# A change to a kernel

A Trainium2 kernel in Tile. Each change is traced through the code before it is run; then its result is given, and at the end why.

## The kernel

This version passes the check below.

~~~python
import math
import concourse.bass as bass
import concourse.tile as tile
from concourse import mybir, bass_isa
from concourse.masks import make_identity
F32 = mybir.dt.float32
F16 = mybir.dt.float16
I32 = mybir.dt.int32
AF = mybir.ActivationFunctionType
ALU = mybir.AluOpType
AX = mybir.AxisListType
PSUM = bass.MemoryType.PSUM
P = 128
D = 256
S = 1024
NT = S // P
H = 16
HD = 64
NPAIR = H // 2
E = 8
HID = 128
MH = 512
EPS = 1e-5
CX = 4.0
CXA = 0.125
CQK = 2.0
AQK = CXA * CQK
CV = 256.0
AV = CXA * CV
CWO = 32.0
CW1 = 32.0
CG = 16.0
CW2 = 32.0
NOSYNC = mybir.DependencyInfo(mybir.DependencyClass.NoSync, mybir.DependencyReason.DATA)
ORDER = (8, 0, 1, 2, 3, 4, 5, 6, 7)
BC = 0
KEEP = 1
SPL = 1
OD = 4
TQ = 0
BXF = 1
BWQ = 1
QG = 'sync'
QO = 'sync'
JL = 0.3
BX = 2
AHEAD = 1
KW = 8
FILL = 0.75
JOBS = (0.35, 0.35, 0.35, 0.1)
BLD = 2
BU = 2
BGB = 4
BH = 1
BAT = 2
PR = (0, 200, 50)
XP = 1
AP_ = 1
SY = 3
OY = 0
MY = 0
GELU_C = 0.044715
PN = 1
RB = 1
BWO = 1
HACT = (1,)
BPT = 3
BPK = 4
LT = 1
LV = 3
NV = 3
LM = 6
CM = 256.0
class Job:
    def __init__(self, prep, burst, second, after=None, dep=None):
        self.prep, self.burst, self.second = prep, burst, second
        self.after, self.dep, self.done = after, dep, False
class Kernel:
    def __init__(self, tc, a, nb):
        self.tc, self.nc, self.a, self.nb = tc, tc.nc, a, nb
        self.n = 0
        self.fill, self.owed = [], 0.0
        self.jobs, self.job_owed, self.runner, self.idle = [], 0.0, self.run_jobs(), True
        self.behind = None
        self.before, self.since, self.in_gelu = {}, {}, False
        self.held, self.kept = {}, []
        self.paced = []
    def tile(self, pool, shape, dt, tag, **kw):
        self.n += 1
        return pool.tile(shape, dt, tag=tag, name=f"{tag}_{self.n}", **kw)
    def S_(self):
        return self.tile(self.psS, [P, 1024], F32, "S")[:]
    def F_(self):
        return self.tile(self.psF, [P, 512], F32, "F")
    def run(self):
        tc = self.tc
        with tc.tile_pool(name="const", bufs=1) as self.cp, \
             tc.tile_pool(name="main", bufs=1) as self.mp, \
             tc.tile_pool(name="dram", bufs=1, space=bass.MemoryType.DRAM) as self.dp, \
             tc.tile_pool(name="psS", bufs=2, space=PSUM) as self.psS, \
             tc.tile_pool(name="psA", bufs=1, space=PSUM) as self.psA, \
             tc.tile_pool(name="psF", bufs=3, space=PSUM) as self.psF:
            self.x1d = [self.tile(self.dp, [S, D], F32, f"x1d{b}") for b in range(self.nb)]
            self.gd = self.tile(self.dp, [2 * self.nb, E, S], F32, "gd")
            self.av = self.tile(self.psA, [P, 512], F32, "av")
            self.xa, self.h, self.ln1, self.unbiased = {}, {}, {}, []
            with tc.tile_pool(name="setup", bufs=3) as self.sp:
                x0 = {i: self.load_x(0, i) for i in range(2)}
                ffn, rest = self.setup_ffn(), self.setup_attention()
                next(ffn)
                self.fronts = [self.front(b, x0 if b == 0 else None) for b in range(min(self.nb, 3))]
                self.jobs += self.fronts[0]
                for _ in self.jobs[0].prep:
                    pass
                self.finish(ffn)
                if AHEAD and self.nb > 1:
                    self.jobs += self.fronts[1]
                self.finish_jobs(self.fronts[0])
                self.finish(rest)
                self.add_bo()
            with tc.tile_pool(name="att", bufs=1) as self.ap:
                self.attention()
                self.drain()
                self.finish_jobs(self.jobs[:])
                self.finish_jobs(self.last)
    def push(self, rank, g):
        at = len(self.fill)
        while at and self.fill[at - 1][0] > rank:
            at -= 1
        self.fill.insert(at, (rank, g))
        return g
    def pump(self, budget, job_budget):
        self.owed += budget
        while self.owed > 0 and self.fill:
            self.step()
        self.owed = min(self.owed, 1.0)
        self.job_owed += job_budget
        while self.job_owed > 0 and not (self.idle and not self.jobs):
            self.job_step()
        self.job_owed = min(self.job_owed, 1.0)
    def step(self):
        item = self.fill[0]
        c = next(item[1], None)
        if c is None:
            self.fill.remove(item)
        else:
            self.owed -= c
    def job_step(self):
        self.job_owed -= next(self.runner)
    def run_jobs(self):
        last = None
        def prep_next():
            if self.jobs and (self.jobs[0].dep is None or self.jobs[0].dep.done):
                next(self.jobs[0].prep, None)
        def end():
            nonlocal last
            if last is not None:
                for c in last.after() if last.after else ():
                    yield c
                last.done = True
                last = None
        while True:
            if not self.jobs or (self.jobs[0].dep and not self.jobs[0].dep.done):
                yield from end()
            while not self.jobs:
                self.idle = True
                yield 0
            self.idle = False
            job = self.jobs.pop(0)
            for _ in job.prep:
                pass
            hp = self.tile(self.mp, [P, 2, E + 1, 512], F16, "hp", bufs=BH)
            for c in job.burst(hp):
                yield c
            yield from end()
            for t in range(4):
                for c in job.second(t, hp):
                    for _ in range(max(1, round(c * PN))):
                        prep_next()
                    yield c
            last = job
    def late(self, i, name):
        if name is not None:
            self.tc.add_manual_dep(i.ins, name, NOSYNC, reason="order")
    def tabled(self, out, in_, func, **kw):
        i = self.nc.scalar.activation(out, in_, func, **kw).ins
        gelu = func == AF.Gelu
        if gelu != self.in_gelu:
            self.before, self.since, self.in_gelu = self.since, {}, gelu
        for name in [self.since["last"]] if func != AF.Tanh and "last" in self.since else self.before.values():
            self.tc.add_manual_dep(i, name, NOSYNC, reason="table order")
        self.since[i.name if func == AF.Tanh else "last"] = i.name
    def drain(self, g=None):
        while self.fill and (g is None or any(x[1] is g for x in self.fill)):
            self.step()
    def finish_jobs(self, jobs):
        while not all(j.done for j in jobs):
            self.job_step()
    def finish(self, g):
        for _ in g:
            pass
    def split_w(self, src, scale, col, name, width):
        nc = self.nc
        C = src.shape[1]
        if name is None:
            hi = self.tile(self.sp, [P, C, width], F16, "sph", bufs=2)
            lo = self.tile(self.sp, [P, C, width], F16, "spl", bufs=2)
        else:
            hi = self.cp.tile([P, C, width], F16, tag=name + "h", name=name + "h")
            lo = self.cp.tile([P, C, width], F16, tag=name + "l", name=name + "l")
        eng = nc.gpsimd if C > 1 and width > E and SPL else nc.vector
        def go():
            for c in range(C):
                x = src[:, c, :]
                if col is None and eng is nc.vector:
                    nc.scalar.mul(hi[:, c, :], x, scale)
                    eng.scalar_tensor_tensor(lo[:, c, :], x, scale, hi[:, c, :], ALU.mult, ALU.subtract)
                else:
                    i = (eng.tensor_scalar(x, x, scale, None, ALU.mult) if col is None else
                         eng.tensor_scalar(x, x, col[:, c:c + 1], scale, ALU.mult, ALU.mult))
                    if eng is nc.vector:
                        self.late(i, self.held.get("router"))
                    nc.scalar.copy(hi[:, c, :], x)
                    eng.tensor_tensor(lo[:, c, :], x, hi[:, c, :], ALU.subtract)
                yield 0
        return hi, lo, go()
    def split_to(self, src, scale, col, dram, at):
        C, width = src.shape[1:]
        hi, lo, g = self.split_w(src, scale, col, None, width)
        yield from g
        for i, t in enumerate((hi, lo)):
            self.nc.sync.dma_start(dram[i, :, at:at + C * width].rearrange("p (c n) -> p c n", c=C), t[:])
    def split_now(self, *args):
        hi, lo, g = self.split_w(*args)
        for _ in g:
            pass
        return hi, lo
    def cols(self, ap, n, name):
        t = self.cp.tile([P, n], F32, tag=name, name=name)
        self.nc.sync.dma_start(t[:], ap.rearrange("(c p) -> p c", p=P), allow_slow_non_contiguous=True)
        return t
    def load_w(self, ap, c, width):
        t = self.tile(self.sp, [P, c, width], F32, "wload")
        self.nc.sync.dma_start(t[:], ap.rearrange("(c p) n -> p c n", p=P))
        return t
    def bias_cols(self, w, bcol, scale, base, name):
        nc = self.nc
        n = base.shape[1]
        out = self.cp.tile([P, n], F32, tag=name, name=name)
        ps = self.av[:, :P]
        for i in range(n):
            for kc in range(2):
                m = nc.tensor.matmul(ps[:, i:i + 1], w[:, kc, i * P:(i + 1) * P], bcol[:, kc:kc + 1],
                                     start=(kc == 0), stop=(kc == 1))
                if kc == 0:
                    self.late(m, self.held["gates"])
        nc.vector.tensor_tensor(out[:], ps[:, :n], base[:], ALU.add)
        nc.vector.tensor_scalar(out[:], out[:], scale, None, ALU.mult)
        return out
    def row_bcast(self, ap, n, name):
        t = self.cp.tile([P, n], F32, tag=name, name=name)
        self.nc.sync.dma_start(t[:], ap.rearrange("(o n) -> o n", o=1).broadcast_to([P, n]))
        return t
    def setup_ffn(self):
        nc, a, cp = self.nc, self.a, self.cp
        self.ident = cp.tile([P, P], F32, tag="ident", name="ident")
        make_identity(nc, self.ident[:])
        gw = self.tile(self.sp, [P, 2, E], F32, "gwl", bufs=1)
        nc.sync.dma_start(gw[:], a["gW"].rearrange("(c p) n -> p c n", p=P))
        self.rs = self.row_bcast(a["rs"], 1, "rs")
        self.mhalf = cp.tile([P, 4, 2], F32, tag="mhalf", name="mhalf")
        nc.gpsimd.memset(self.mhalf[:], -0.5)
        wf = self.tile(self.sp, [P, E + 1, 512], F32, "wf", bufs=1)
        for kc in range(2):
            nc.sync.dma_start(wf[:, :E, kc * HID:(kc + 1) * HID],
                              a["W1f"][:, kc * P:(kc + 1) * P, :].rearrange("e p h -> p e h"))
            nc.sync.dma_start(wf[:, E, kc * HID:(kc + 1) * HID], a["Ws1"][kc * P:(kc + 1) * P, :])
        self.b1 = cp.tile([P, E + 1], F32, tag="b1f", name="b1f")
        nc.sync.dma_start(self.b1[:, :E], a["b1f"].rearrange("e p -> p e"), allow_slow_non_contiguous=True)
        nc.sync.dma_start(self.b1[:, E:], a["bs1"].rearrange("(p o) -> p o", o=1), allow_slow_non_contiguous=True)
        nc.sync.dma_start(wf[:, :E, 2 * HID:], a["W2f"].rearrange("e p n -> p e n"))
        nc.sync.dma_start(wf[:, E, 2 * HID:], a["Ws2"])
        b2 = self.tile(self.sp, [E + 1, 1, D], F32, "b2f", bufs=1)
        nc.sync.dma_start(b2[:E, 0, :], a["b2f"])
        nc.sync.dma_start(b2[E:E + 1, 0, :], a["bs2"].rearrange("(o n) -> o n", o=1))
        self.gw = self.split_now(gw, CW1, None, "gw", E)
        self.rank = cp.tile([P, E, 4], F32, tag="rank", name="rank")
        nc.gpsimd.iota(self.rank[:], [[-1, E], [0, 4]], base=E, channel_multiplier=0,
                       allow_small_or_imprecise_dtypes=True)
        self.gt3 = cp.tile([P, S], F16, tag="gt3", name="gt3")
        self.b23 = cp.tile([P, D], F16, tag="b23", name="b23")
        nc.gpsimd.memset(self.gt3[:], 0.0)
        nc.gpsimd.memset(self.b23[:], 0.0)
        for r in (0, 64):
            nc.gpsimd.memset(self.gt3[r:r + E + 1, :], CG)
        yield 0
        self.wfs = cp.tile([P, E + 1, 2, 512], F16, tag="wfs", name="wfs")
        for e in range(E + 1):
            self.late(nc.scalar.mul(self.wfs[:, e, 0, :], wf[:, e, :], CW1), self.held["hi"])
            nc.vector.scalar_tensor_tensor(self.wfs[:, e, 1, :], wf[:, e, :], CW1, self.wfs[:, e, 0, :],
                                           ALU.mult, ALU.subtract)
        b2h = self.b23[:E + 1]
        nc.scalar.mul(b2h, b2[:, 0, :], CW2)
        nc.scalar.mul(self.b23[32:32 + E + 1], b2[:, 0, :], CW2)
        nc.vector.scalar_tensor_tensor(self.b23[64:64 + E + 1], b2[:, 0, :], CW2, b2h, ALU.mult, ALU.subtract)
    def setup_attention(self):
        nc, a, cp = self.nc, self.a, self.cp
        self.mk = cp.tile([P, 2, P], F16, tag="mk", name="mk")
        nc.gpsimd.memset(self.mk[:], 0.0)
        nc.gpsimd.memset(self.mk[0:1, 0, P - 1:P], -999.0)
        nc.gpsimd.memset(self.mk[0:1, 1, 0:1], 1.0)
        self.low = []
        for j in range(2):
            t = cp.tile([P, 2, S], F16, tag=f"low{j}", name=f"low{j}")
            r = 64 - 64 * j
            nc.gpsimd.memset(t[r:r + 64], 0.0)
            nc.gpsimd.memset(t[r:r + 1, 1, :], CM)
            nc.sync.dma_start(t[r + 1:r + 2, 1, S - P:], self.mk[0:1, 0, :])
            nc.sync.dma_start(t[r + 1:r + 2, 0, 0:P], self.mk[0:1, 1, :])
            self.low.append(t)
        self.V = []
        for i in range(NV):
            t = cp.tile([P, NT, 2, 129], F16, tag=f"V{i}", name=f"V{i}")
            nc.gpsimd.memset(t[:, :, :, 64:65], 1.0)
            self.V.append(t)
        yield 0
        self.wqd = self.tile(self.dp, [NPAIR, P, 3, 2, 2, P], F16, "wqd")
        self.bqkv = []
        for i, n in enumerate("qkv"):
            s = self.cols(a[f"ln{n}_s"], 2, f"ln{n}s")
            bc = self.cols(a[f"ln{n}_b"], 2, f"ln{n}b")
            base = self.cols(a[f"b{n}"], NPAIR, f"b{n}base")
            w = self.load_w(a[f"W{n}"], 2, H * HD)
            bias = self.bias_cols(w, bc, AQK if i < 2 else AV, base, f"bias{n}")
            yield 0
            hi, lo, g = self.split_w(w, CQK if i < 2 else CV, s, None, H * HD)
            yield from g
            for l, t in enumerate((hi, lo)):
                for kc in range(2):
                    nc.sync.dma_start(self.wqd[:, :, i, l, kc].rearrange("c p n -> p c n"),
                                      t[:, kc].rearrange("p (c n) -> p c n", c=NPAIR))
            self.bqkv.append(bias)
        self.wod = self.tile(self.dp, [2, P, 8 * D], F16, "wod")
        w = self.load_w(a["Wo"], 8, D)
        self.bo = self.row_bcast(a["bo"], D, "bo")
        bv = self.tile(self.sp, [P, NPAIR, P], F32, "bvb", bufs=1)
        nc.vector.tensor_copy(bv[:], self.bqkv[2][:].unsqueeze(2).to_broadcast([P, NPAIR, P]))
        ps = self.av[:, :D]
        for c in range(NPAIR):
            nc.tensor.matmul(ps, bv[:, c, :], w[:, c, :], start=(c == 0), stop=(c == NPAIR - 1))
        nc.vector.scalar_tensor_tensor(self.bo[:], ps, 1.0 / AV, self.bo[:], ALU.mult, ALU.add)
        yield from self.split_to(w, CWO, None, self.wod, 0)
        s = self.cols(a["lnm_s"], 2, "lnms")
        bc = self.cols(a["lnm_b"], 2, "lnmb")
        base = self.cols(a["b1"], 4, "b1base")
        w = self.load_w(a["W1"], 2, MH)
        self.mb1 = self.bias_cols(w, bc, 1.0, base, "mb1")
        hi, lo, g = self.split_w(w, CW1, s, "mw1", MH)
        yield from g
        self.mw1 = hi, lo
        w = self.load_w(a["W2"], 4, D)
        hi, lo, g = self.split_w(w, CW2, None, "mw2", D)
        yield from g
        self.mw2 = hi, lo
        self.mb2 = self.row_bcast(a["b2"], D, "mb2")
    def stats(self, x, mv, r, nb, twice=False):
        nc = self.nc
        for t in range(4):
            st = self.tile(self.mp, [P, 6], F32, "bst", bufs=2)
            nc.vector.bn_stats(st[:], x[:, t, :])
            nc.vector.bn_aggr(mv[:, t, :], st[:])
            if t % 2:
                yield 0
        k = 2 if twice else 1
        v = self.tile(self.mp, [P, 4, 2], F32, "var", bufs=2)[:, :, :k]
        c = 1.0 if twice else CX
        nc.gpsimd.tensor_scalar(v[:, :, 0], mv[:, :, 1], EPS, 1.0 / c ** 2, ALU.add, ALU.mult)
        if twice:
            nc.gpsimd.tensor_scalar(v[:, :, 1], mv[:, :, 1], (1.0 + EPS) / CXA ** 2, EPS ** 2 / CXA ** 2,
                                    ALU.mult, ALU.add)
        nc.gpsimd.tensor_tensor(r[:, :, :k], v, self.mhalf[:, :, :k], ALU.pow)
        nb = nb[:, :, :k]
        nc.gpsimd.tensor_tensor(nb, r[:, :, :k], mv[:, :, 0:1].to_broadcast([P, 4, k]), ALU.mult)
        nc.gpsimd.tensor_scalar(nb, nb, -1.0, 0.0, ALU.mult, ALU.add)
        yield 0
    def ln_tiles(self, name, bufs=2):
        return [self.tile(self.mp, [P, 4, 2], F32, name + n, bufs=bufs) for n in ("mv", "r", "nb")]
    def transposed(self, x, r, nb, xt, dma):
        nc = self.nc
        for g in range(0, 4, 2):
            xn = self.tile(self.mp, [P, 2, D], F32, "ld", bufs=BLD)
            for t in range(2):
                i = g + t
                nc.scalar.activation(xn[:, t, :], x[:, i, :], AF.Identity, bias=nb[:, i:i + 1], scale=r[:, i:i + 1])
            if dma:
                st = self.tile(self.mp, [P, 2, 2, D], F16, "xs", bufs=2)
                nc.scalar.copy(st[:, :, 0], xn[:])
                (nc.gpsimd if XP else nc.vector).tensor_tensor(st[:, :, 1], xn[:], st[:, :, 0], ALU.subtract)
                nc.sync.dma_start_transpose(xt[:, g:g + 2].rearrange("p t i c -> p (t i) c"),
                                            st[:].rearrange("p t i c -> p (t i c)"))
            else:
                ps = self.S_()[:, :512]
                pv = ps.rearrange("p (t k c) -> p t k c", t=2, k=2)
                for t in range(2):
                    for kc in range(2):
                        nc.tensor.transpose(pv[:, t, kc, :], xn[:, t, kc * P:(kc + 1) * P], self.ident[:])
                hi = nc.scalar.copy(xt[:, g:g + 2, 0:2, :], pv)
                lo = nc.vector.tensor_tensor(xt[:, g:g + 2, 2:4, :], pv, xt[:, g:g + 2, 0:2, :], ALU.subtract)
                if "lo" not in self.held and g:
                    self.held["hi"], self.held["lo"] = hi.ins.name, lo.ins.name
            yield 0
    def half_tile(self):
        return self.tile(self.mp, [P, 4, 4, P], F16, "xF", bufs=BXF)
    def mm(self, *args, start, **kw):
        i = self.nc.tensor.matmul(*args, start=start, **kw).ins
        if start and self.behind is not None:
            self.tc.add_manual_dep(i, self.behind, NOSYNC, reason="pace")
    def mm3(self, out, wh, wl, xh, xl, first=True, last=True):
        mm = self.mm
        mm(out, wh, xh, start=first, stop=False)
        mm(out, wh, xl, start=False, stop=False)
        mm(out, wl, xh, start=False, stop=last)
    def router(self, xt, slot, half, burst):
        nc, wk = self.nc, self.mp
        gh, gl = self.gw
        n = 4
        ps = self.S_() if burst else self.F_()
        for t in range(n):
            o = ps[:, t * E:(t + 1) * E]
            for kc in range(2):
                self.mm3(o, xt[:, t, kc, :], xt[:, t, 2 + kc, :], gh[:, kc, :], gl[:, kc, :],
                         first=(kc == 0), last=(kc == 1))
        scratch = self.av[:, 260:].rearrange("p (a b) -> p a b", b=4)
        def psum(i, k=E):
            return scratch[:, i:i + k].rearrange("p e t -> p t e")
        def sbuf(tag, k=E):
            return self.tile(wk, [P, k, n], F32, tag)[:].rearrange("p e t -> p t e")
        rank = self.rank[:].rearrange("p e t -> p t e")
        sc, eq, nxt, f, den, wt, g0 = psum(0), psum(8), psum(16), psum(24, 1), psum(25, 1), psum(26, 2), psum(32)
        self.tabled(sc, ps[:, :n * E].rearrange("p (t e) -> p t e", e=E), AF.Exp, scale=-1.0 / (CX * CW1))
        nc.vector.tensor_scalar(sc, sc, 1.0, None, ALU.add)
        nc.vector.reciprocal(sc, sc)
        nc.vector.tensor_scalar(sc, sc, self.rs[:], None, ALU.mult)
        yield 0
        tops = sbuf("tops", 2)
        ones = []
        cur = sc
        for i in range(2):
            nc.vector.tensor_reduce(tops[:, :, i:i + 1], cur, AX.X, ALU.max)
            nc.vector.tensor_tensor(eq, cur, tops[:, :, i:i + 1].to_broadcast([P, n, E]), ALU.is_equal)
            nc.vector.tensor_tensor(eq, eq, rank, ALU.mult)
            nc.vector.tensor_reduce(f, eq, AX.X, ALU.max)
            oh = sbuf(f"oh{i}")
            nc.vector.tensor_tensor(oh, rank, f.to_broadcast([P, n, E]), ALU.is_equal)
            ones.append(oh)
            if i == 0:
                nc.vector.scalar_tensor_tensor(nxt, oh, -1e30, sc, ALU.mult, ALU.add)
                cur = nxt
            yield 0
        nc.vector.tensor_reduce(den, tops, AX.X, ALU.add)
        nc.vector.reciprocal(den, den)
        nc.vector.tensor_scalar(den, den, CG, None, ALU.mult)
        nc.vector.tensor_tensor(wt, tops, den.to_broadcast([P, n, 2]), ALU.mult)
        g = sbuf("gates")
        nc.vector.tensor_tensor(g0, ones[0], wt[:, :, 0:1].to_broadcast([P, n, E]), ALU.mult)
        nc.vector.tensor_tensor(g, ones[1], wt[:, :, 1:2].to_broadcast([P, n, E]), ALU.mult)
        nc.vector.tensor_tensor(g, g, g0, ALU.add)
        yield 0
        gt = self.tile(wk, [E, 512], F32, "ld", bufs=BLD)
        ps = self.S_() if burst else self.F_()
        for t in range(4):
            last = nc.tensor.transpose(ps[:E, t * P:(t + 1) * P], g[:, t, :], self.ident[:])
        self.held.setdefault("gates", last.ins.name)
        o = slice(half * 512, half * 512 + 512)
        gp = ps[:E, :512]
        nc.scalar.copy(gt[:], gp)
        getattr(nc, QO).dma_start(self.gd[slot, :, o], gt[:])
        nc.scalar.copy(self.gt3[:E, o], gp)
        nc.scalar.copy(self.gt3[64:64 + E, o], gp)
        last = nc.vector.tensor_tensor(self.gt3[32:32 + E, o], gp, self.gt3[:E, o], ALU.subtract)
        self.held.setdefault("router", last.ins.name)
        yield 0
    def ffn(self, x, slot, half, burst, after, dep=None):
        nc, wk = self.nc, self.mp
        mm = self.mm
        xt = None
        def prep():
            nonlocal xt
            mv, r, nb = self.ln_tiles("f")
            yield from self.stats(x(), mv, r, nb)
            xt = self.half_tile()
            yield from self.transposed(x(), r[:, :, 0], nb[:, :, 0], xt, not burst)
            yield from self.router(xt, slot, half, burst)
        def burst(hp):
            hs = slice(half * 512, half * 512 + 512)
            for i, e in enumerate(ORDER):
                ps = self.F_()
                for kc in range(2):
                    ks = slice(kc * HID, (kc + 1) * HID)
                    self.mm3(ps[:].rearrange("p (t c) -> p t c", t=4), self.wfs[:, e, 0, ks], self.wfs[:, e, 1, ks],
                             xt[:, :, kc, :], xt[:, :, 2 + kc, :], first=(kc == 0), last=(kc == 1))
                u = ps[:]
                self.tabled(u, u, AF.Gelu, bias=self.b1[:, e:e + 1], scale=1.0 / (CX * CW1))
                if e == E:
                    nc.scalar.mul(hp[:, 0, e], u, CG)
                    nc.vector.scalar_tensor_tensor(hp[:, 1, e], u, CG, hp[:, 0, e], ALU.mult, ALU.subtract)
                    continue
                gb = self.tile(wk, [P, 512], F32, "gb", bufs=BGB)
                getattr(nc, QG).dma_start(gb[:], self.gd[slot, e, hs].unsqueeze(0).broadcast_to([P, 512]))
                nc.vector.tensor_tensor(u, u, gb[:], ALU.mult)
                nc.scalar.copy(hp[:, 0, e], u)
                nc.vector.tensor_tensor(hp[:, 1, e], u, hp[:, 0, e], ALU.subtract)
            yield BC
        def second(t, hp):
            acc = self.F_()[:, :D]
            ts = slice(t * P, (t + 1) * P)
            tg = slice(half * 512 + t * P, half * 512 + (t + 1) * P)
            for n, e in enumerate(ORDER):
                wh, wl = self.wfs[:, e, 0, 256:], self.wfs[:, e, 1, 256:]
                self.mm3(acc, hp[:, 0, e, ts], hp[:, 1, e, ts], wh, wl, first=(n == 0), last=False)
                if (n + 1) % SY == 0 and n < E:
                    yield .325 * SY
            self.mm(acc, self.gt3[:, tg], self.b23[:], start=False, stop=True)
            xs = x()[:, t, :]
            nc.vector.scalar_tensor_tensor(xs, acc, 0.5 / (CG * CW2), xs, ALU.mult, ALU.add)
            yield .325 * ((E + 1) % SY or SY)
        return Job(prep(), burst, second, after, dep)
    def half_of(self, a, half):
        return a[half * 512:half * 512 + 512].rearrange("(t p) d -> p t d", p=P)
    def load_x(self, b, half):
        x = self.tile(self.mp, [P, 4, D], F32, "x", bufs=BX)
        getattr(self.nc, QO).dma_start(x[:], self.half_of(self.a["x"][b], half))
        return x
    def front(self, b, xs=None):
        nc = self.nc
        self.ln1[b] = []
        xs = xs or {}
        def job(half):
            def x():
                if half not in xs:
                    xs[half] = self.load_x(b, half)
                return xs[half]
            def after():
                getattr(nc, QO).dma_start(self.half_of(self.x1d[b], half), x()[:])
                ln = self.ln_tiles("a", 6)
                self.ln1[b].append(ln)
                yield from self.stats(x(), *ln, True)
                if b == 0:
                    yield from self.front_ln(b, half, x())
            return self.ffn(x, 2 * b, half, b == 0, after=after)
        return [job(0), job(1)]
    def front_ln(self, b, half, x=None):
        nc, mp = self.nc, self.mp
        if half == 0:
            self.h[b] = self.tile(mp, [P, NT, D], F32, "h", bufs=2)
            self.xa[b] = self.tile(mp, [P, NT, 4, P], F16, "xA")
        hs = slice(half * 4, half * 4 + 4)
        h, xa = self.h[b][:, hs], self.xa[b][:, hs]
        if x is None:
            x = h
            getattr(nc, QO).dma_start(h, self.half_of(self.x1d[b], half))
        _, r, nb = self.ln1[b][half]
        yield from self.transposed(x, r[:, :, 1], nb[:, :, 1], xa, b > 0)
        for t in range(4):
            nc.gpsimd.tensor_scalar(h[:, t, :], x[:, t, :], r[:, t, 0:1], nb[:, t, 0:1], ALU.mult, ALU.add)
        self.unbiased.append(h)
        if b:
            self.add_bo()
        yield 0
    def add_bo(self):
        for h in self.unbiased:
            self.nc.gpsimd.tensor_tensor(h, h, self.bo[:].unsqueeze(1).to_broadcast([P, 4, D]), ALU.add)
        self.unbiased = []
    def project_qk(self, b, p):
        nc = self.nc
        xa = self.xa[b]
        if (b, p) not in self.wq:
            self.load_wq(b, p)
        w = self.wq[b, p]
        st = self.tile(self.ap, [P, 2, 2, S], F16, "qk", bufs=2)
        self.staged[b, p] = st
        for i in range(2):
            wh, wl, bias = w[:, i, 0], w[:, i, 1], self.bqkv[i]
            hi, lo = st[:, i, 0], st[:, i, 1]
            for g in range(2):
                o = slice(g * 512, g * 512 + 512)
                ps = self.F_()
                for kc in range(2):
                    self.mm3(ps[:].rearrange("p (t c) -> p t c", t=4), wh[:, kc], wl[:, kc],
                             xa[:, g * 4:g * 4 + 4, kc, :], xa[:, g * 4:g * 4 + 4, 2 + kc, :],
                             first=(kc == 0), last=(kc == 1))
                nc.scalar.activation(hi[:, o], ps[:], AF.Identity, bias=bias[:, p:p + 1], scale=1.0)
                nc.vector.scalar_tensor_tensor(lo[:, o], ps[:], bias[:, p:p + 1], hi[:, o], ALU.add, ALU.subtract)
                yield 1.3
    def load_wq(self, b, p):
        w = self.tile(self.mp, [P, 3, 2, 2, P], F16, "wq", bufs=BWQ)
        self.nc.sync.dma_start(w[:], self.wqd[p])
        self.wq[b, p] = w
    def stack(self, b, p, j):
        dma = self.nc.sync.dma_start
        st = self.staged[b, p]
        own, other = slice(j * 64, j * 64 + 64), slice(64 - j * 64, 128 - j * 64)
        AC = self.tile(self.ap, [P, 2, S], F16, "AC", bufs=2)
        low = self.low[j]
        parts = st[own].rearrange("p i l s -> p (i l) s")
        dma(AC[own], st[own, :, 0])
        dma(AC[other], parts[:, 1:3])
        dma(low[own], parts[:, 0:4:3])
        self.stacks[b, p, j] = AC, low
    def project_v(self, b, p):
        nc = self.nc
        xa = self.xa[b]
        V = self.V[(b * NPAIR + p) % NV]
        w = self.wq.pop((b, p))
        wh, wl = w[:, 2, 0], w[:, 2, 1]
        for g in range(2):
            ps = self.F_()
            for t in range(4):
                for kc in range(2):
                    self.mm3(ps[:, t * P:(t + 1) * P], xa[:, g * 4 + t, kc, :], xa[:, g * 4 + t, 2 + kc, :], wh[:, kc], wl[:, kc],
                             first=(kc == 0), last=(kc == 1))
            src = ps[:].rearrange("p (t j d) -> p t j d", t=4, j=2)
            vs = V[:, g * 4:g * 4 + 4]
            nc.scalar.copy(vs[:, :, :, 0:64], src)
            nc.vector.tensor_tensor(vs[:, :, :, 65:129], src, vs[:, :, :, 0:64], ALU.subtract)
            yield 1.4
    def att_transposed(self, b, p, att):
        nc = self.nc
        st = self.tile(self.ap, [P, 2, S], F16, "pk", bufs=BPK)
        av = att[:].rearrange("p t d -> p (t d)")
        nc.scalar.copy(st[:, 0], av)
        (nc.gpsimd if AP_ else nc.vector).tensor_tensor(st[:, 1], av, st[:, 0], ALU.subtract)
        aT = self.tile(self.ap, [P, 2, S], F16, "aT", bufs=BAT)
        nc.sync.dma_start_transpose(aT[:].rearrange("p i (t c) -> p (i t) c", c=P), st[:].rearrange("p i k -> p (i k)"))
        self.aT[b, p] = aT[:, 0], aT[:, 1]
        yield 0.3
    def maxima(self, i):
        nc, ap = self.nc, self.ap
        mm = nc.tensor.matmul
        b, p, j = self.heads[i // NT]
        t = i % NT
        AC, low = self.stacks[b, p, j]
        qs = slice(t * P, (t + 1) * P)
        ps = self.S_()
        for h in range(2):
            hs = slice(h * 512, h * 512 + 512)
            mm(ps[:, hs], AC[:, 0, qs], AC[:, 1, hs], start=True, stop=(h == 0 or t > 0), skip_group_check=True)
        if t == 0:
            mm(ps[:, S - P:], self.mk[:, 1, :], self.mk[:, 0, :], start=False, stop=True, skip_group_check=True)
        if t % 4 == 0:
            self.mx = self.tile(ap, [P, 4], F32, "mx", bufs=2)
        nc.vector.tensor_reduce(self.mx[:, t % 4:t % 4 + 1], ps, AX.X, ALU.max, negate=True)
        if t % 4 == 3:
            tp = self.F_()
            nc.tensor.transpose(tp[:4, :P], self.mx[:], self.ident[:])
            row = self.tile(ap, [4, P], F16, "mrow", bufs=2)
            nc.vector.tensor_scalar(row[:], tp[:4, :P], 1.0 / CM, None, ALU.mult)
            r = 64 - 64 * j
            to = low[r:r + 1, 0, (t - 3) * P:(t + 1) * P]
            nc.sync.dma_start(to.rearrange("o (t c) -> o t c", c=P), row[:])
    def scores(self, i):
        nc, ap = self.nc, self.ap
        mm = nc.tensor.matmul
        AC, low = self.stacks[self.heads[i // 8]]
        qs = slice(i % 8 // 4 * 512, i % 8 // 4 * 512 + 512)
        ps = self.S_()
        for c in range(2):
            k = i % 4 * 2 + c
            ks, o = slice(k * P, (k + 1) * P), ps[:, c * 512:c * 512 + 512]
            mm(o, low[:, 1, ks], low[:, 0, qs], start=True, stop=False, skip_group_check=True)
            mi = mm(o, AC[:, 1, ks], AC[:, 0, qs], start=False, stop=True, skip_group_check=True)
        self.paced.append(mi.ins.name)
        pt = self.tile(ap, [P, S], F32, "pt", bufs=BPT)
        self.tabled(pt[:], ps, AF.Exp)
        self.live[i] = pt
    def turned(self, i):
        nc = self.nc
        pt = self.live[i]
        pk = self.tile(self.ap, [P, 2, S], F16, "pk", bufs=BPK)
        if HACT[i % len(HACT)]:
            nc.scalar.copy(pk[:, 0], pt[:])
        else:
            nc.vector.tensor_copy(pk[:, 0], pt[:])
        nc.gpsimd.tensor_tensor(pk[:, 1], pt[:], pk[:, 0], ALU.subtract)
        self.live[i] = pk
    def values(self, i):
        nc, ap = self.nc, self.ap
        mm = nc.tensor.matmul
        b, p, j = self.heads[i // 8]
        half, n = i % 8 // 4, i % 4
        pk = self.live.pop(i)
        V = self.V[(b * NPAIR + p) % NV]
        avt = self.av[:, :260].rearrange("p (t d) -> p t d", t=4)
        for t in range(4):
            o = avt[:, t]
            for c in range(2):
                ps = slice(c * 512 + t * P, c * 512 + (t + 1) * P)
                v = V[:, n * 2 + c, j, :]
                mm(o[:, 0:65], pk[:, 0, ps], v[:, 0:65], start=(n == 0 and c == 0 and t == 0), stop=False,
                   skip_group_check=True)
                mm(o[:, 0:64], pk[:, 0, ps], v[:, 65:129], start=False, stop=False, skip_group_check=True)
                mm(o[:, 0:65], pk[:, 1, ps], v[:, 0:65], start=False, stop=(n == 3 and c == 1), skip_group_check=True)
        if n == 3:
            if j == 0 and half == 0:
                self.att[b, p] = self.tile(ap, [P, NT, P], F32, "at")
            rc = self.tile(ap, [P, 4], F32, "rc", bufs=2)
            nc.vector.reciprocal(rc[:], avt[:, :, 64])
            nc.vector.tensor_tensor(self.att[b, p][:, half * 4:half * 4 + 4, j * 64:j * 64 + 64], avt[:, :, 0:64],
                                    rc[:].unsqueeze(2).to_broadcast([P, 4, 64]), ALU.mult)
    def attention(self):
        self.staged, self.stacks, self.aT, self.live, self.att, self.wq = {}, {}, {}, {}, {}, {}
        pairs = [(b, p) for b in range(self.nb) for p in range(NPAIR)]
        self.heads = [(b, p, j) for b, p in pairs for j in range(2)]
        N = len(self.heads) * 8
        fronts, backs = dict(enumerate(self.fronts)), {}
        self.owed = self.job_owed = 0.0
        later = []
        qk, pv = {}, {}
        def ahead(i):
            q, s = divmod(i, 16)
            if q < len(pairs):
                b, p = pairs[q]
                if s == 0:
                    if p == 0 and b > 0:
                        self.finish_jobs(fronts[b])
                        if b - 2 in backs:
                            self.finish_jobs(backs[b - 2])
                        self.push(1, self.front_ln(b, 0))
                        self.push(1, self.front_ln(b, 1))
                    qk[q] = self.push(1, self.project_qk(b, p))
                    pv[q] = self.push(1, self.project_v(b, p))
                if s == 15:
                    self.drain(pv[q])
            q, s = divmod(i - 16, 16)
            if 0 <= q < len(pairs):
                if s in (0, 8):
                    self.stack(*pairs[q], s // 8)
            m = i - 17
            if 0 <= m < N:
                with self.tc.high_priority(offset=PR[1]):
                    self.maxima(m)
        A = 17 + LM
        for i in range(A):
            if i == 1:
                self.drain(pv[0])
            ahead(i)
        for k in range(2 if AHEAD else 1, min(3, self.nb)):
            self.jobs += fronts[k]
        for i in range(N + LV):
            if i < N:
                b = self.heads[i // 8][0]
            ahead(i + A)
            if 0 <= i - LT < N:
                with self.tc.high_priority(offset=PR[0]):
                    self.turned(i - LT)
            if i < N:
                with self.tc.high_priority(offset=PR[1]):
                    self.scores(i)
            self.behind = self.paced[max(0, min(i, N - 1) - KW)]
            self.pump(FILL, JOBS[b % len(JOBS)] if i < N - 16 else JL)
            if 0 <= i - LV < N:
                b, p, j = self.heads[(i - LV) // 8]
                with self.tc.high_priority(offset=PR[2]):
                    self.values(i - LV)
                if (i - LV) % 8 == 7 and j == 1:
                    self.push(0, self.att_transposed(b, p, self.att.pop((b, p))))
                    if p % 2:
                        later.append((i + OD, b, p))
            if later and (i >= later[0][0] or i == N + LV - 1):
                _, b, p = later.pop(0)
                self.push(2, self.outproj(b, p - 1))
                if p == NPAIR - 1:
                    backs[b] = self.back(b)
                    self.push(2, self.queue(backs[b], b))
                    if b + 3 < self.nb:
                        fronts[b + 3] = self.front(b + 3)
                        self.push(2, self.queue(fronts[b + 3]))
    def outproj(self, b, p):
        nc, mp = self.nc, self.mp
        h = self.h[b]
        w = self.tile(mp, [P, 2, 2, D], F16, "wo", bufs=BWO)
        getattr(nc, QO).dma_start(w[:], self.wod[:, :, p * D:p * D + 2 * D].rearrange("i p (c n) -> p i c n", c=2))
        aT = [self.aT.pop((b, p + c)) for c in range(2)]
        for g in range(4):
            ps = self.F_()
            for t in range(2):
                ts = slice((g * 2 + t) * P, (g * 2 + t + 1) * P)
                for c in range(2):
                    self.mm3(ps[:, t * D:(t + 1) * D], aT[c][0][:, ts], aT[c][1][:, ts], w[:, 0, c], w[:, 1, c],
                             first=(c == 0), last=(c == 1))
                if t == 0 and OY:
                    yield 0.65
            hv = h[:, g * 2:g * 2 + 2, :].rearrange("p t d -> p (t d)")
            nc.vector.scalar_tensor_tensor(hv, ps[:], 1.0 / (AV * CWO), hv, ALU.mult, ALU.add)
            yield 0.65 if OY else 1.3
    def queue(self, jobs, b=None):
        if b == self.nb - 2:
            self.kept = jobs[-KEEP:]
            jobs = jobs[:-KEEP]
        elif b == self.nb - 1 and self.kept:
            jobs = jobs[:2] + self.kept + jobs[2:]
        self.jobs += jobs
        yield 0
    def back(self, b):
        nc, mp = self.nc, self.mp
        h = self.h[b]
        burst = b == self.nb - 1
        def half_h(half):
            return lambda: h[:, half * 4:half * 4 + 4]
        def after(half):
            getattr(nc, QO).dma_start(self.half_of(self.a["out"][b], half), half_h(half)())
            yield 0
        m = [self.mlp(b, half, half_h(half)(), burst) for half in range(2)]
        self.last = [self.ffn(half_h(half), 2 * b + 1, half, burst, lambda half=half: after(half), m[half])
                     for half in range(2)]
        return m + self.last
    def mlp(self, b, half, h, burst):
        nc, mp = self.nc, self.mp
        w1h, w1l = self.mw1
        w2h, w2l = self.mw2
        xt = None
        def prep():
            nonlocal xt
            mv, r, nb = self.ln_tiles("f")
            yield from self.stats(h, mv, r, nb)
            xt = self.half_tile()
            yield from self.transposed(h, r[:, :, 0], nb[:, :, 0], xt, not burst)
            for g in range(0, 4, 2):
                y = self.tile(mp, [P, 2, D], F32, "ld", bufs=BLD)
                getattr(nc, QO).dma_start(y[:], self.half_of(self.x1d[b], half)[:, g:g + 2])
                hv = h[:, g:g + 2, :]
                nc.gpsimd.tensor_tensor(hv, hv, y[:], ALU.add)
                nc.gpsimd.tensor_tensor(hv, hv, self.mb2[:].unsqueeze(1).to_broadcast([P, 2, D]), ALU.add)
                yield 0
        def burst(hp):
            for c in range(4):
                cs = slice(c * P, (c + 1) * P)
                ps = self.F_()
                for kc in range(2):
                    self.mm3(ps[:].rearrange("p (t c) -> p t c", t=4), w1h[:, kc, cs], w1l[:, kc, cs],
                             xt[:, :, kc, :], xt[:, :, 2 + kc, :], first=(kc == 0), last=(kc == 1))
                v = self.tile(mp, [P, 512], F32, "u", bufs=BU)[:]
                u = ps[:]
                nc.scalar.activation(u, u, AF.Identity, bias=self.mb1[:, c:c + 1], scale=1.0 / (CX * CW1))
                nc.scalar.activation(v, u, AF.Square)
                nc.vector.scalar_tensor_tensor(v, v, 1.0 / GELU_C, u, ALU.add, ALU.mult)
                self.tabled(v, v, AF.Tanh, scale=GELU_C * math.sqrt(2.0 / math.pi))
                nc.vector.scalar_tensor_tensor(u, v, 1.0, u, ALU.add, ALU.mult)
                nc.scalar.mul(hp[:, 0, c], u, CG / 2)
                nc.vector.scalar_tensor_tensor(hp[:, 1, c], u, CG / 2, hp[:, 0, c], ALU.mult, ALU.subtract)
                yield MY
        def second(t, hp):
            acc = self.F_()[:, :D]
            ts = slice(t * P, (t + 1) * P)
            for c in range(4):
                self.mm3(acc, hp[:, 0, c, ts], hp[:, 1, c, ts], w2h[:, c, :], w2l[:, c, :],
                         first=(c == 0), last=(c == 3))
            hv = h[:, t, :]
            nc.vector.scalar_tensor_tensor(hv, acc, 1.0 / (CG * CW2), hv, ALU.mult, ALU.add)
            yield 1.3
        return Job(prep(), burst, second)
_MAP = {"x": "L0_attn_x", "gW": "L0_ffn_gate_W", "W1f": "L0_ffn_W1", "b1f": "L0_ffn_b1", "W2f": "L0_ffn_W2",
        "b2f": "L0_ffn_b2", "Ws1": "L0_ffn_Ws1", "bs1": "L0_ffn_bs1", "Ws2": "L0_ffn_Ws2", "bs2": "L0_ffn_bs2",
        "rs": "L0_ffn_route_scale"}
for _n in ("lnq_s", "lnq_b", "Wq", "bq", "lnk_s", "lnk_b", "Wk", "bk", "lnv_s", "lnv_b", "Wv", "bv", "Wo", "bo",
           "lnm_s", "lnm_b", "W1", "b1", "W2", "b2"):
    _MAP[_n] = "L0_attn_" + _n
def kernel(**inputs):
    import numpy as _np
    import concourse.bacc as _bacc
    from concourse.bass_utils import run_bass_kernel_spmd as _run
    nc = _bacc.Bacc("TRN2", target_bir_lowering=False, num_devices=1)
    arrays, aps = {}, {}
    for short, name in _MAP.items():
        v = _np.ascontiguousarray(inputs[name])
        if v.ndim == 0:
            v = v.reshape(1)
        arrays[f"in_{name}_dram"] = v
        aps[short] = nc.dram_tensor(f"in_{name}_dram", v.shape, mybir.dt.from_np(v.dtype), kind="ExternalInput").ap()
    shape = arrays["in_L0_attn_x_dram"].shape
    aps["out"] = nc.dram_tensor("out_0_dram", shape, F32, kind="ExternalOutput").ap()
    with tile.TileContext(nc, schedule_with_timeline_sim=True) as tc:
        Kernel(tc, aps, shape[0]).run()
    r = _run(nc, [arrays], core_ids=[0])
    return r.results[0]["out_0_dram"]
~~~

## The check

Each version is built for the chip and then run in the instruction-level simulator with its race detector on. The run must end, and the outputs must be finite and agree with the reference within bounds. A version can fail by a data race, a semaphore race, a deadlock, NaN or inf, wrong values, a read of memory that it has not written, or a refusal by the build. The simulator fills memory that was never written with NaN and refuses most reads of bytes that still belong to an earlier tile. Tile gives a tile its slot at its first write; tiles of one tag take their slots in the order in which the code first writes them, while other ready work may be reordered; a deadlock over slots is found when the kernel is built.

## Change 1, to the kernel above

~~~diff
--- before.py
+++ after.py
@@ -49,8 +49,8 @@
 FILL = 0.75
 JOBS = (0.35, 0.35, 0.35, 0.1)
 BLD = 2
-BU = 2
-BGB = 4
+BU = 3
+BGB = 3
 BH = 1
 BAT = 2
 PR = (0, 200, 50)
@@ -115,8 +115,9 @@
                 self.finish(ffn)
                 if AHEAD and self.nb > 1:
                     self.jobs += self.fronts[1]
+                self.job_step()
+                self.finish(rest)
                 self.finish_jobs(self.fronts[0])
-                self.finish(rest)
                 self.add_bo()
             with tc.tile_pool(name="att", bufs=1) as self.ap:
                 self.attention()
@@ -293,12 +294,23 @@
         nc.gpsimd.memset(self.b23[:], 0.0)
         for r in (0, 64):
             nc.gpsimd.memset(self.gt3[r:r + E + 1, :], CG)
+        self.sel = cp.tile([P, E, P], F16, tag="sel", name="sel")
+        nc.gpsimd.memset(self.sel[:], 0.0)
+        for r in (0, 32):
+            nc.gpsimd.affine_select(out=self.sel[:], in_=self.sel[:], compare_op=ALU.not_equal, fill=1.0, base=-r,
+                                    pattern=[[-1, E], [0, P]], channel_multiplier=1)
         yield 0
         self.wfs = cp.tile([P, E + 1, 2, 512], F16, tag="wfs", name="wfs")
-        for e in range(E + 1):
-            self.late(nc.scalar.mul(self.wfs[:, e, 0, :], wf[:, e, :], CW1), self.held["hi"])
-            nc.vector.scalar_tensor_tensor(self.wfs[:, e, 1, :], wf[:, e, :], CW1, self.wfs[:, e, 0, :],
-                                           ALU.mult, ALU.subtract)
+        for e in ORDER:
+            hi, lo = (self.wfs[:, e, k, :2 * HID] for k in range(2))
+            nc.scalar.mul(hi, wf[:, e, :2 * HID], CW1)
+            nc.vector.scalar_tensor_tensor(lo, wf[:, e, :2 * HID], CW1, hi, ALU.mult, ALU.subtract)
+        for e in ORDER:
+            hi, lo = (self.wfs[:, e, k, 2 * HID:] for k in range(2))
+            w = wf[:, e, 2 * HID:]
+            self.late(nc.scalar.mul(hi, w, CW2), self.held["hi"])
+            nc.gpsimd.tensor_scalar(w, w, CW2, 1.0, ALU.mult, ALU.mult)
+            nc.gpsimd.tensor_tensor(lo, w, hi, ALU.subtract)
         b2h = self.b23[:E + 1]
         nc.scalar.mul(b2h, b2[:, 0, :], CW2)
         nc.scalar.mul(self.b23[32:32 + E + 1], b2[:, 0, :], CW2)
@@ -430,7 +442,7 @@
             for kc in range(2):
                 self.mm3(o, xt[:, t, kc, :], xt[:, t, 2 + kc, :], gh[:, kc, :], gl[:, kc, :],
                          first=(kc == 0), last=(kc == 1))
-        scratch = self.av[:, 260:].rearrange("p (a b) -> p a b", b=4)
+        scratch = ps[:, 512 if burst else 256:][:, :256].rearrange("p (a b) -> p a b", b=4)
         def psum(i, k=E):
             return scratch[:, i:i + k].rearrange("p e t -> p t e")
         def sbuf(tag, k=E):
@@ -466,15 +478,17 @@
         nc.vector.tensor_tensor(g, ones[1], wt[:, :, 1:2].to_broadcast([P, n, E]), ALU.mult)
         nc.vector.tensor_tensor(g, g, g0, ALU.add)
         yield 0
-        gt = self.tile(wk, [E, 512], F32, "ld", bufs=BLD)
+        if not burst:
+            gt = self.tile(wk, [E, 512], F32, "ld", bufs=BLD)
         ps = self.S_() if burst else self.F_()
         for t in range(4):
             last = nc.tensor.transpose(ps[:E, t * P:(t + 1) * P], g[:, t, :], self.ident[:])
         self.held.setdefault("gates", last.ins.name)
         o = slice(half * 512, half * 512 + 512)
         gp = ps[:E, :512]
-        nc.scalar.copy(gt[:], gp)
-        getattr(nc, QO).dma_start(self.gd[slot, :, o], gt[:])
+        if not burst:
+            nc.scalar.copy(gt[:], gp)
+            getattr(nc, QO).dma_start(self.gd[slot, :, o], gt[:])
         nc.scalar.copy(self.gt3[:E, o], gp)
         nc.scalar.copy(self.gt3[64:64 + E, o], gp)
         last = nc.vector.tensor_tensor(self.gt3[32:32 + E, o], gp, self.gt3[:E, o], ALU.subtract)
@@ -483,7 +497,7 @@
     def ffn(self, x, slot, half, burst, after, dep=None):
         nc, wk = self.nc, self.mp
         mm = self.mm
-        xt = None
+        xt, spread = None, burst
         def prep():
             nonlocal xt
             mv, r, nb = self.ln_tiles("f")
@@ -499,15 +513,21 @@
                     ks = slice(kc * HID, (kc + 1) * HID)
                     self.mm3(ps[:].rearrange("p (t c) -> p t c", t=4), self.wfs[:, e, 0, ks], self.wfs[:, e, 1, ks],
                              xt[:, :, kc, :], xt[:, :, 2 + kc, :], first=(kc == 0), last=(kc == 1))
-                u = ps[:]
-                self.tabled(u, u, AF.Gelu, bias=self.b1[:, e:e + 1], scale=1.0 / (CX * CW1))
+                u = self.tile(wk, [P, 512], F32, "u", bufs=BU)[:] if spread else ps[:]
+                self.tabled(u, ps[:], AF.Gelu, bias=self.b1[:, e:e + 1], scale=1.0 / (CX * CW1))
                 if e == E:
                     nc.scalar.mul(hp[:, 0, e], u, CG)
                     nc.vector.scalar_tensor_tensor(hp[:, 1, e], u, CG, hp[:, 0, e], ALU.mult, ALU.subtract)
                     continue
-                gb = self.tile(wk, [P, 512], F32, "gb", bufs=BGB)
-                getattr(nc, QG).dma_start(gb[:], self.gd[slot, e, hs].unsqueeze(0).broadcast_to([P, 512]))
-                nc.vector.tensor_tensor(u, u, gb[:], ALU.mult)
+                if spread:
+                    if e % 2 == 0:
+                        two = self.S_()
+                    gb = two[:, e % 2 * 512:e % 2 * 512 + 512]
+                    nc.tensor.matmul(gb, self.sel[:, e, :], self.gt3[:, hs], start=True, stop=True)
+                else:
+                    gb = self.tile(wk, [P, 512], F32, "gb", bufs=BGB)[:]
+                    getattr(nc, QG).dma_start(gb, self.gd[slot, e, hs].unsqueeze(0).broadcast_to([P, 512]))
+                nc.vector.tensor_tensor(u, u, gb, ALU.mult)
                 nc.scalar.copy(hp[:, 0, e], u)
                 nc.vector.tensor_tensor(hp[:, 1, e], u, hp[:, 0, e], ALU.subtract)
             yield BC
~~~

### Trace

1. The diff, in order.
- `BU` 2→3, `BGB` 4→3: slots of tags "u" and "gb", 2048 B each per partition.
- `run`: one `job_step()`, then `finish(rest)`, then `finish_jobs(self.fronts[0])`.
- `setup_ffn`: new `sel` [128, 8, 128] F16; `wfs` filled in two passes, with the W2 low part on GpSimd.
- `router`: scratch moves from bank `av` into the router's own PSUM tile; `gt` and the write of `gd` go under `if not burst`.
- `ffn`: `spread = burst`; Gelu goes to a "u" tile, and gates come from a matmul into an S tile when `spread`, otherwise from `gd` through "gb".

2. Space. Const grows by 2048 B for `sel`, "gb" falls by 2048 and "u" grows by 2048, so the net is +2048 B. Attention phase: const is about 55,650 B. Main: hp 18,432, h 16,384, x 8,192, xA 8,192, gb 6,144, u 6,144, ld, xs and xF 4,096 each, wq 3,072, wo 2,048, small ones about 1,312, giving 82,208. Attention: qk 16,384, pk 16,384, pt 12,288, AC and aT 8,192 each, at 4,096, small ones 640, giving 66,176. The total is about 204,030 B against about 208 KiB. It fits. PSUM is still 4 + 1 + 3 = 8 banks.

3. Setup order. `job_step()` pops `fronts[0][0]`, whose prep was already run out by `for _ in self.jobs[0].prep`, runs its burst and yields `BC`. Does `rest` miss a name? `bias_cols` reads `held["gates"]` and `split_w` reads `held.get("router")`; both are set in that first prep. `add_bo` still follows both. The third job's burst still comes before `end()` marks job 1 done, as before. This closes.

4. `sel`. The affine value is p − r − e: for r=0 a 1.0 stands at p=e, for r=32 at p=32+e. In e=0: rows 0 and 32; e=7: rows 7 and 39. `gt3` has gates hi in rows 0..7 and residual in 32..39, so the matmul gives hi + lo for each column. Row 8 and rows 64..72 meet zeros. All of `gt3` was memset before, so no unwritten row enters. The operands are F16 in SBUF, 512 columns, one bank each. `gt3[64:64+E]` is not doubled in. Values are right.

5. `two`. `ORDER` is 8, 0, 1, ..., 7. Trip 8 takes `continue`; trip e=0 allocates an S tile, e=1 uses its second bank, e=2 allocates anew, e=7 uses columns 512..1023 of the fourth. No name is read before assignment. `tensor_tensor(u, u, gb)` has u in SBUF and gb in PSUM, so only one PSUM input, as the Trainium skill's PSUM page requires.

6. `wfs`. The first pass covers columns 0..255, the second 256..511, for all nine e. `CW2` = `CW1` = 32. GpSimd touches only `w`, `hi`, `lo` in SBUF. `held["hi"]` was set in `transposed` at g=2. Closes.

7. Scratch. If `burst` is truthy, `ps` is an S tile of 1024 columns, and 512..767 lies in its second bank, away from the logits in 0..31. `psum(32)` ends at block 40, i.e. column 160 of 256. The second `ps` is a new tile, and `g0` is read before the transposes. Scratch parts are all written before being read. Closes.

8. Who writes `gd` now? The only writer is `getattr(nc, QO).dma_start(self.gd[slot, :, o], gt[:])`, under `if not burst`. What value does `burst` hold there? The call is `self.router(xt, slot, half, burst)` inside `prep`, a nested generator of `ffn`. `ffn` has the parameter `burst`, but then executes `def burst(hp):` in the same scope, which rebinds that name. `prep` closes over the variable, not over its earlier value. `prep()` is called only in `return Job(prep(), burst, second, after, dep)`, after the rebinding, and its body starts later still. So in every `prep`, `burst` is a function object and truthy.

9. The consequence for both branches. In `router`, `not burst` is False for every slot, so `gt` is never made and `gd` is never written. The old code wrote `gd` unconditionally, so the rebinding only sent it to S tiles and PE transposes. `spread`, by contrast, is assigned by `xt, spread = None, burst` before the `def`, so it holds the real boolean: b == 0 in `front`, b == nb−1 in `back`.

10. Are there jobs with `spread` False? First trips: b=0 front, slot 0, spread True, gates from the matmul, fine. `front(1)`, slot 2: spread is False, and its burst at e=0 runs `dma_start(gb, self.gd[2, 0, hs]...)`. With nb > 1, `back(0)`, slot 1, also has spread False. Last: `back(nb-1)` is True. So whenever nb ≥ 2 the load reads `gd` bytes that nobody wrote. The input shape is not printed, and for nb = 1 every job spreads; but `min(self.nb, 3)`, `b + 3 < self.nb`, the four entries of `JOBS` and `queue` with `self.nb - 2` are written for several batches.

11. Could another path fill those bytes? `gd` is named at its creation, in the guarded store and in this load; no memset touches it. Its tile has no first write at all. The read would bring NaN into `gb`, then through `tensor_tensor(u, u, gb)` into `hp`, the output rows and `x1d`.

12. Slots. "u" in a spread burst is released after its hi and lo are made, with three slots; S tiles are released after the second multiply of each pair. No circular wait appears, and the `late` edge of the W2 pass names a copy in `transposed` issued before it.

13. Weighing. Space, selector, scratch and order hold. The guard reads a shadowed name while the load reads the saved boolean, so on any schedule with more than one batch the first fault expected is the load from never-written `gd`. NaN in the output is what it would look like if the read itself is not caught. The forecast is a read of unwritten memory; the remaining doubt is the batch count.

Verdict before the run: it reads memory that it has not written, or goes out of bounds (chance of passing: 4 in 100).

### Result

The version produced NaN or inf.

~~~text
NonfiniteError: gd_5_76 has 65536 nan elements, 100%
~~~

## Trying a fix

Steps 8 to 11 found it. The name gd_5_76 is the tile `gd`; 65536 equals both one load's 128 x 512 elements and the whole tile for four batches. The guards must test the saved `spread`; the shadowed `burst` may go on choosing the working S tiles and PE transposes.

~~~diff
--- before.py
+++ after.py
@@ -433,5 +433,5 @@
         mm(out, wh, xl, start=False, stop=False)
         mm(out, wl, xh, start=False, stop=last)
-    def router(self, xt, slot, half, burst):
+    def router(self, xt, slot, half, burst, spread):
         nc, wk = self.nc, self.mp
         gh, gl = self.gw
@@ -479,5 +479,5 @@
         nc.vector.tensor_tensor(g, g, g0, ALU.add)
         yield 0
-        if not burst:
+        if not spread:
             gt = self.tile(wk, [E, 512], F32, "ld", bufs=BLD)
         ps = self.S_() if burst else self.F_()
@@ -487,5 +487,5 @@
         o = slice(half * 512, half * 512 + 512)
         gp = ps[:E, :512]
-        if not burst:
+        if not spread:
             nc.scalar.copy(gt[:], gp)
             getattr(nc, QO).dma_start(self.gd[slot, :, o], gt[:])
@@ -505,5 +505,5 @@
             xt = self.half_tile()
             yield from self.transposed(x(), r[:, :, 0], nb[:, :, 0], xt, not burst)
-            yield from self.router(xt, slot, half, burst)
+            yield from self.router(xt, slot, half, burst, spread)
         def burst(hp):
             hs = slice(half * 512, half * 512 + 512)
~~~

Every job that loads `gd` now has `spread` False in its own `router`, which stores the same slot and half first. Spread jobs neither store nor load it. The PSUM tiles stay as they were built, and `gt` reuses the "ld" slots as in the passing kernel, so no space is added. The remaining risks are a check that covers the whole `gd` tile, whose spread slots stay unwritten, and a later fault that the NaN hid. Chance of passing: 82 in 100.

The patched version passed the check.

The patched version passed; it was not run on a chip. The patch cures the fault: each job that loads `gd` now stores the same slot and half first, and spread jobs still skip the store. It gives up nothing of the change. The PSUM choice in `router` still follows the truthy `burst`, so its `F_()` branch stays unused. Testing `spread` there too would be a separate change, which the fault in `gd` does not need.

## Why change 1 failed

The deciding rule is Python scoping, seen in the code: a closure reads a variable when it runs, and `def burst(hp):` has rebound the parameter `burst` by then. Before change 1 the same shadowing stood, harmless to `gd` because the store was unconditional.

On a chip the gates would be whatever bytes lay in that DRAM. Not run.

The trace in hindsight. The forecast was right in cause: a load from never-written `gd`. The result is classed as NaN or inf, not as the unwritten-memory read of the verdict, and it names NaN in `gd` itself, where steps 11 and 13 expected NaN further on, in `gb`, `hp` and the output. Step 8 decided it, by asking what `burst` holds inside `prep`; steps 9 and 10 added that `spread` holds the boolean and that such jobs still load.

Step 10 left the batch count open, inferred from code written for several batches. The failure itself shows that `nb` is at least 2, since with one batch every job spreads and none loads `gd`. The patched version leaves the reordered setup and the `sel` gates alone and passes, which agrees with steps 3 to 6 finding no fault there.

To carry over. When a change puts a formerly unconditional store under a flag, check which value the flag holds where the store runs, above all in a nested generator whose enclosing function later defines a function of the same name. Then compare it with the flag that guards the load.
